# A change to a kernel

A Trainium2 kernel in raw Bass. Each change is traced through the code before it is run; then its result is given, and at the end why.

## The inputs

From the reference program:

~~~python
kernel_name = 'mk_dlrm_tower_d1_rec_r8_bd6c0c'
~~~

The reference program's inputs, by name, type and shape:

~~~text
dense_ctx: float32 [2048, 16]
ids: int32 [2048, 40]
tbl_0: float32 [1250, 32]
tbl_1: float32 [125000, 32]
tbl_2: float32 [125000, 32]
tbl_3: float32 [1000, 32]
tbl_4: float32 [1250, 32]
tbl_5: float32 [12500, 32]
tbl_6: float32 [12500, 32]
tbl_7: float32 [12500, 32]
tbl_8: float32 [1250, 32]
tbl_9: float32 [1250, 32]
tbl_10: float32 [12500, 32]
tbl_11: float32 [125000, 32]
tbl_12: float32 [1250, 32]
tbl_13: float32 [1000, 32]
tbl_14: float32 [1250, 32]
tbl_15: float32 [1250, 32]
tbl_16: float32 [125000, 32]
tbl_17: float32 [1000, 32]
tbl_18: float32 [1250, 32]
tbl_19: float32 [12500, 32]
tbl_20: float32 [12500, 32]
tbl_21: float32 [1000, 32]
tbl_22: float32 [12500, 32]
tbl_23: float32 [12500, 32]
tbl_24: float32 [1000, 32]
tbl_25: float32 [1250, 32]
tbl_26: float32 [1000, 32]
tbl_27: float32 [12500, 32]
tbl_28: float32 [12500, 32]
tbl_29: float32 [1250, 32]
tbl_30: float32 [12500, 32]
tbl_31: float32 [1000, 32]
tbl_32: float32 [125000, 32]
tbl_33: float32 [1250, 32]
tbl_34: float32 [1000, 32]
tbl_35: float32 [1000, 32]
tbl_36: float32 [1250, 32]
tbl_37: float32 [1250, 32]
tbl_38: float32 [1250, 32]
tbl_39: float32 [1000, 32]
W_top1: float32 [796, 512]
b_top1: float32 [512]
W_top2: float32 [512, 256]
b_top2: float32 [256]
W_top3: float32 [256, 1]
L0_rec_W: float32 [780, 32, 32]
~~~

## The kernel

This version passes the check below. Lines that stand in the diff are not repeated here, as marked.

~~~python
from contextlib import ExitStack
import numpy as np
import concourse.bass as bass
from concourse import mybir
B, F, D = 2048, 40, 32
P = 128
NB = 256
G = B // NB
T = NB // P
FC = P // D
C = F // FC
PARTS = 4
NCTX = 16
N1, N2 = 512, 256
M1, M2 = N1 // P, N2 // P
UNITS = [(ci, cj) for cj in range(C) for ci in range(cj + 1)]
NU = len(UNITS)
START = [c * (c + 1) // 2 for c in range(C + 1)]
UPB = 8
NZ = (NU + 1 + UPB - 1) // UPB
SLOTS = 5
SPLITS = 5
TILES = 2 * C + FC * (NU - C)
# ... lines 24 to 33 stand in the diff
    full = u - cj
    return 2 * cj + q if ci == cj else 2 * C + FC * full + q
def split_of(u):
    return tile_of(u, 0) // (FC * SU)
def fields_of(u, q, s):
    ci, cj = UNITS[u]
    if ci == cj:
        return FC * cj + (s + 1 + q) % FC, FC * cj + s
    return FC * ci + q, FC * cj + s
# ... lines 43 to 56 stand in the diff
        def ps(name, shape, dt):
# ... lines 58 to 75 stand in the diff
        ctx_t = sb("ctx_t", [P, NB], F32)
        w1_s = sb("w1_s", [P, NZ, N1], F32)
        w2_s = sb("w2_s", [P, M1, N2], F32)
        w3_s = sb("w3_s", [P, M2], F32)
        b1_s = sb("b1_s", [P, M1], F32)
        b2_s = sb("b2_s", [P, M2], F32)
        h1 = sb("h1", [P, M1, NB], F32)
        h2 = sb("h2", [P, M2, NB], F32)
        y_s = sb("y_s", [1, NB], F32)
# ... lines 85 to 93 stand in the diff
        gathered = [sem(f"gathered{s}") for s in range(SLOTS)]
# ... lines 95 to 107 stand in the diff
        y_ready = sem("y_ready")
        multiplied = sem("multiplied")
        reduced = sem("reduced")
        ctx_added = sem("ctx_added")
        z_copied = sem("z_copied")
        ctx_loaded = sem("ctx_loaded")
# ... lines 114 to 120 stand in the diff
                pool.wait_ge(ids_ready[c], g * 16 + 16)
                if not first or c >= SLOTS:
                    pool.wait_ge(transposed, g * C + (c - SLOTS + 1))
                pool.sem_inc(chunk_begun, 1)
                for t in range(T):
                    for f in range(FC):
                        k = t * FC + f
                        pool.indirect_dma_start(
                            out=rows[:, slot, t, f * D:(f + 1) * D], out_offset=None,
                            in_=tables[FC * c + f],
                            in_offset=bass.IndirectOffsetOnAxis(ap=idx[:, c, k:k + 1], axis=0),
                        ).then_inc(gathered[slot], 16)
        def gathered_value(g, c):
            per = 16 * T * FC
            return g * (per * C // SLOTS) + per * (c // SLOTS + 1)
        @block.gpsimd
        def _(pool):
            gather_group(pool, 0, True)
            with pool.Fori(1, G) as g:
                gather_group(pool, g, False)
        @block.sync
# ... lines 142 to 155 stand in the diff
                sp.wait_ge(gathered[c % SLOTS], gathered_value(g, c))
                sp.dma_start(idx[:, c, :], ids[:, bass.ds(g + 1, 1), c, :].rearrange("p a k -> p (a k)")).then_inc(ids_ready[c], 16)
            def load_ctx(g):
                sp.dma_start(ctx_t[0:NCTX, :], ctx[:, bass.ds(g * NB, NB)]).then_inc(ctx_loaded, 16)
# ... lines 160 to 178 stand in the diff
            sp.dma_start(w3_s[:, :], w3).then_inc(mlp_weights, 16)
            sp.dma_start(b1_s[:, :], b1).then_inc(mlp_weights, 16)
            sp.dma_start(b2_s[:, :], b2).then_inc(mlp_weights, 16)
            for c in range(C // 2, C):
                reload_ids(0, c)
            with sp.Fori(1, G - 1) as g:
                sp.wait_ge(ctx_added, g)
                load_ctx(g)
                for c in range(C // 2):
                    reload_ids(g, c)
                store_y(g - 1, bank_x_uses(g) + Y_USES)
                for c in range(C // 2, C):
                    reload_ids(g, c)
# ... lines 192 to 222 stand in the diff
            if ci == 0:
                v.wait_ge(stack_ready, g * C + (cj + 1))
            v.wait_ge(y_ready, g * NU + (p + 1))
            if p >= 2:
                v.wait_ge(reduced, g * NU + (p - 1))
            elif p == 0 and not first:
                v.wait_ge(reduced, g * NU)
            nc.vector.tensor_tensor(
# ... lines 231 to 278 stand in the diff
                a.wait_ge(multiplied, g * NU + START[c - SLOTS + 1])
            elif not young:
                a.wait_ge(multiplied, g * NU - NU + START[c + C - SLOTS + 1])
            nc.scalar.activation(x_chunk[:, c % SLOTS, :], p_x[:, 0:NB], ACT.Copy).then_inc(bank_x_read, 1)
            if not young:
# ... lines 284 to 295 stand in the diff
                nc.scalar.activation(h1[:, i, :], p_x[:, 0:NB], ACT.Relu,
                                     bias=b1_s[:, i:i + 1]).then_inc(bank_x_read, 1)
            elif i < M1 + M2:
                m = i - M1
                nc.scalar.activation(h2[:, m, :], p_x[:, 0:NB], ACT.Relu,
                                     bias=b2_s[:, m:m + 1]).then_inc(bank_x_read, 1)
            else:
# ... lines 303 to 340 stand in the diff
            scalar_group(a, G - 1, last=True)
            for i in range(PIECES):
                piece_out(a, G - 1, i, False)
        def transpose_chunk(t, n, c, bank_uses, young):
            t.wait_ge(x_low, n + 1)
            if not (young and c == 0):
# ... lines 347 to 359 stand in the diff
                t.wait_ge(stack_ready, g * C + (cj + 1))
            if first and (p == 0 or split_of(p) > max(split_of(u) for u in range(p))):
                t.wait_ge(s_placed[split_of(p)], N_PLACED)
            if p >= 2:
                t.wait_ge(multiplied, g * NU + (p - 1))
            elif p == 0 and not first:
                t.wait_ge(multiplied, g * NU)
            for q in range(n_tiles(p)):
# ... lines 368 to 383 stand in the diff
            if m == 0 and k >= 2:
                t.wait_ge(z_copied, g * NZ + (k - 1))
            elif p == 0 and not first:
                t.wait_ge(z_copied, g * NZ)
            t.wait_ge(multiplied, g * NU + (p + 1))
            for q in range(n_tiles(p)):
                begin = not any(n_tiles(u) > q for u in range(UPB * k, p))
                end = k < NZ - 1 and not any(n_tiles(u) > q for u in range(p + 1, UPB * (k + 1)))
                last = nc.tensor.matmul(p_z[D * q:D * q + D, k % 2, 0:NB], sel_s[:, m, :],
                                        prod[:, p % 2, q, :], start=begin, stop=end)
            last.then_inc(reduced, 1)
        def add_ctx(t, g):
            t.wait_ge(ctx_loaded, g * 16 + 16)
            for q in range(FC):
                last = nc.tensor.matmul(p_z[D * q:D * q + D, (NZ - 1) % 2, 0:NB], selc_s[:, q, :], ctx_t[:, :],
                                        start=False, stop=True)
            last.then_inc(ctx_added, 1)
        def dense_piece(t, g, i, bank_uses):
            if i == 0:
                t.wait_ge(z_copied, g * NZ + NZ)
            t.wait_ge(bank_x_read, bank_uses)
            if i < M1:
                for k in range(NZ):
                    last = nc.tensor.matmul(p_x[:, 0:NB], w1_s[:, k, i * P:(i + 1) * P], z[:, k, :],
                                            start=k == 0, stop=k == NZ - 1)
            elif i < M1 + M2:
                m = i - M1
                for k in range(M1):
                    last = nc.tensor.matmul(p_x[:, 0:NB], w2_s[:, k, m * P:(m + 1) * P], h1[:, k, :],
                                            start=k == 0, stop=k == M1 - 1)
            else:
                for k in range(M2):
                    last = nc.tensor.matmul(p_x[0:1, 0:NB], w3_s[:, k:k + 1], h2[:, k, :],
                                            start=k == 0, stop=k == M2 - 1)
            last.then_inc(piece_done, 1)
# ... lines 419 to 430 stand in the diff
                interact(t, g, p, first)
            reduce(t, g, NU - 2, first)
            reduce(t, g, NU - 1, first)
            add_ctx(t, g)
# ... lines 435 to 446 stand in the diff
            t.wait_ge(mlp_weights, 16 * 5)
            with t.Fori(1, G - 1) as g:
                tensor_group(t, g)
            uses = tensor_group(t, G - 1, last=True)
            for i in range(PIECES):
                dense_piece(t, G - 1, i, uses + i)
def _layouts():
    pair_of = {}
    for i in range(F):
        for j in range(i + 1, F):
            pair_of[i, j] = pair_of[j, i] = len(pair_of) // 2
    tile_pairs = np.zeros((TILES, FC), np.int64)
    z_pair = np.full(NZ * P, -1, np.int64)
    seen = set()
    for u in range(NU):
        for q in range(n_tiles(u)):
            for s in range(FC):
                pair = pair_of[fields_of(u, q, s)]
                tile_pairs[tile_of(u, q), s] = pair
                if pair not in seen:
                    seen.add(pair)
                    z_pair[(u // UPB) * P + D * q + FC * (u % UPB) + s] = pair
    for r in range(NCTX):
        z_pair[(NU // UPB) * P + D * (r // FC) + FC * (NU % UPB) + r % FC] = F * (F - 1) // 2 + r
    sel = np.zeros((P, UPB, D), np.float32)
    for s in range(FC):
        for m in range(UPB):
            sel[D * s:D * s + D, m, FC * m + s] = 1
# ... lines 475 to 485 stand in the diff
    w = w.reshape(CU, FC, FC, D, D)
    w1 = np.zeros((NZ * P, N1), np.float32)
    w1[z_pair >= 0] = a["W_top1"][z_pair[z_pair >= 0]]
    arrays = {
        "ids_in": ids,
        "ctx_in": a["dense_ctx"].T,
        "w_in": w.transpose(1, 3, 0, 2, 4).reshape(P, CU, P),
        "wt_in": w.transpose(1, 4, 0, 2, 3).reshape(P, CU, P),
        "w1_in": w1.reshape(NZ, P, N1).transpose(1, 0, 2),
        "b1_in": a["b_top1"].reshape(M1, P).T,
        "w2_in": a["W_top2"].reshape(M1, P, N2).transpose(1, 0, 2),
        "b2_in": a["b_top2"].reshape(M2, P).T,
# ... lines 498 to 503 stand in the diff
    arrays = {k: np.ascontiguousarray(v) for k, v in {**arrays, **tables}.items()}
    nc = bacc.Bacc("TRN2", target_bir_lowering=False, num_devices=1)
    aps = {k: nc.dram_tensor(k, v.shape, mybir.dt.from_np(v.dtype), kind="ExternalInput").ap()
# ... lines 507 to 513 stand in the diff
~~~

## The check

Each version is built for the chip and then run in the instruction-level simulator with its race detector on. The run must end, and the outputs must be finite and agree with the reference within bounds. A version can fail by a data race, a semaphore race, a deadlock, NaN or inf, wrong values, a read of memory that it has not written, or a refusal by the build. The simulator fills memory that was never written with NaN and refuses most reads of bytes that still belong to an earlier tile. The race detector takes semaphore waits and drains, with what follows from them, as order. Queue order serves between TensorE's matmuls and transposes, except in the row-tile case below; on another engine it does not order a compute instruction's write after an earlier compute instruction's read, whatever the distance. It also counts as data races, when nothing orders them, two engines on one PSUM bank and 32-partition quadrant, reads included; two matmuls from different row tiles of one tiling mode into one bank and quadrant; and two Pool instructions in which different Q7 cores both read or both write the same 16 partitions, the cores being counted from each operand's start partition. A wait on an engine's compute instruction covers its earlier compute instructions. Most reads of SBUF or PSUM bytes last written under another tensor's name are refused, padding included.

## Change 1, to the kernel above

~~~diff
--- before.py
+++ after.py
@@ -24,10 +24,18 @@
 CU = TILES // FC
 SU = CU // SPLITS
 PIECES = M1 + M2 + 1
-F32, BF16, I32, U32 = mybir.dt.float32, mybir.dt.bfloat16, mybir.dt.int32, mybir.dt.uint32
+NS = 16
+EXPONENT = 0x7F800000
+TINY = 2.0 ** -60
+X_EXP, S_EXP = 13, 12
+F32, F16, BF16 = mybir.dt.float32, mybir.dt.float16, mybir.dt.bfloat16
+I32, U32 = mybir.dt.int32, mybir.dt.uint32
+AX = mybir.AxisListType
 ALU, ACT = mybir.AluOpType, mybir.ActivationFunctionType
-LEAD_H, LEAD_R, LEAD_L, LEAD_T = 6, 5, 4, 3
-PIECE_AT = {1: 0, 2: 1, 4: 2, 5: 3, 6: 4, 8: 5, 9: 6}
+LEAD_S, LEAD_L, LEAD_T = 6, 4, 3
+PIECE_AT = {1: 0, 2: 1, 4: 2, 5: 3, 9: 4, 10: 5, 11: 6}
+TURN_AT = {UPB * k + 6: k for k in range(NZ - 1)} | {49: NZ - 1}
+UNDO_AT = {UPB * k + 8 - (k > 0): k for k in range(NZ - 1)} | {50: NZ - 1}
 SPLIT_AT = {-6: 0, -5: 1, 1: 2, 7: 3, 18: 4}
 def tile_of(u, q):
     ci, cj = UNITS[u]
@@ -43,14 +51,21 @@
 def n_tiles(u):
     return 2 if UNITS[u][0] == UNITS[u][1] else FC
 EARLY = sum(START[c] < LEAD_T for c in range(C))
-Y_USES = PIECES + sum(0 <= START[c] - LEAD_T <= max(PIECE_AT) for c in range(C))
-def bank_x_uses(g):
-    return g * (C + PIECES) + (EARLY - PIECES)
 def chunks_at(p, lead):
     own = [(c, False) for c in range(C) if START[c] - lead == p]
     nxt = [(c, True) for c in range(C) if START[c] - lead + NU == p]
     return own + nxt
-def build(nc, ids, ctx, w, wt, w1, b1, w2, b2, w3, sel, selc, eyef, tables, out):
+def bank_x_steps(p, first=False, last=False):
+    steps = [("chunk", c, nxt) for c, nxt in chunks_at(p, LEAD_T) if not (nxt and last)]
+    steps += [("turn", TURN_AT[p], False)] if p in TURN_AT else []
+    steps += [("undo", UNDO_AT[p], False)] if p in UNDO_AT else []
+    steps += [("dense", PIECE_AT[p], False)] if p in PIECE_AT and not first else []
+    return steps
+USES = sum(len(bank_x_steps(p)) for p in range(NU))
+Y_USES = sum(len(bank_x_steps(p)) for p in range(max(PIECE_AT) + 1))
+def bank_x_uses(g):
+    return g * USES + (EARLY - PIECES)
+def build(nc, ids, ctx, w, wt, w1, b1, w2, b2, w3, sel, selc, sel_undo, undo_rows, eyef, tables, out):
     with ExitStack() as stack:
         def sb(name, shape, dt):
             return stack.enter_context(nc.sbuf_tensor(name, shape, dt))
@@ -58,18 +73,30 @@
             return stack.enter_context(nc.psum_tensor(name, shape, dt))
         def sem(name):
             return stack.enter_context(nc.semaphore(name))
-        s_first = sb("s_first", [P, TILES, P], BF16)
-        s_second = sb("s_second", [P, TILES, P], BF16)
-        w_sum = sb("w_sum", [P, SU, P], F32)
-        w_swapped = sb("w_swapped", [P, SU, P], F32)
-        s_h = sb("s_h", [P, 2, SU, P], BF16)
-        s_m = sb("s_m", [P, 2, SU, P], BF16)
-        s_l = sb("s_l", [P, 2, SU, P], BF16)
+        s_parts = sb("s_parts", [P, TILES, P], F16)
+        w_sum = sb("w_sum", [P, CU, P], F32)
+        w_swapped = sb("w_swapped", [P, CU, P], F32)
+        s_h = sb("s_h", [P, 2, SU, P], F16)
+        s_l = sb("s_l", [P, 2, SU, P], F16)
+        w_max = sb("w_max", [P, SPLITS + 1], F32)
+        w_max_all = sb("w_max_all", [1, 3], F32)
+        ones = sb("ones", [1, P], F32)
+        s_power = sb("s_power", [P, 1], F32)
+        s_scale = sb("s_scale", [P, 1], F32)
+        undo_rows_s = sb("undo_rows_s", [NS, 2], F32)
+        undo_scale = sb("undo_scale", [NS, 1], F32)
+        sel_undo_f = sb("sel_undo_f", [NS, NZ, P], F32)
+        sel_undo_s = sb("sel_undo_s", [NS, NZ, P], BF16)
+        x_max = sb("x_max", [P, 2, T], F32)
+        x_clamped = sb("x_clamped", [P, 2, T], F32)
+        x_power = sb("x_power", [P, T, NS], F32)
+        x_scale = sb("x_scale", [P, 2, T], F32)
+        powers_t = sb("powers_t", [NS, NB], BF16)
+        undo = sb("undo", [P, 2, NB], F32)
         idx = sb("idx", [P, C, T * FC], I32)
         rows = sb("rows", [P, SLOTS, T, P], F32)
-        parts = sb("parts", [P, 2, T * FC, PARTS, D], BF16)
-        rest = sb("rest", [P, 2, T * FC, D], F32)
-        x_stack = sb("x_stack", [P, F, NB], BF16)
+        parts = sb("parts", [P, 2, T, FC, 2, D], F16)
+        x_stack = sb("x_stack", [P, F, NB], F16)
         x_chunk = sb("x_chunk", [P, SLOTS, NB], F32)
         prod = sb("prod", [P, 2, FC, NB], F32)
         z = sb("z", [P, NZ, NB], F32)
@@ -85,9 +112,9 @@
         sel_s = sb("sel_s", [P, UPB, D], F32)
         selc_s = sb("selc_s", [P, FC, D], F32)
         eye_f = sb("eye_f", [P, P], F32)
-        eye_b = sb("eye_b", [P, P], BF16)
+        eye_h = sb("eye_h", [P, P], F16)
         p_y = ps("p_y", [P, 2, FC, NB], F32)
-        p_stack = ps("p_stack", [P, FC, NB], BF16)
+        p_stack = ps("p_stack", [P, FC, NB], F16)
         p_x = ps("p_x", [P, 512], F32)
         p_z = ps("p_z", [P, 2, 512], F32)
         ids_ready = [sem(f"ids_ready{c}") for c in range(C)]
@@ -95,13 +122,19 @@
         chunk_begun = sem("chunk_begun")
         consts = sem("consts")
         mlp_weights = sem("mlp_weights")
-        w_loaded = sem("w_loaded")
-        s_summed, s_high, s_rest, s_mid, s_parts = (sem(n) for n in
-                                                    ("s_summed", "s_high", "s_rest", "s_mid", "s_parts"))
+        w_loaded = [sem(f"w_loaded{k}") for k in range(SPLITS)]
+        wt_loaded = [sem(f"wt_loaded{k}") for k in range(SPLITS)]
+        w_maxed, w_turned, w_power_known, s_power_out, s_scaled = (
+            sem(n) for n in ("w_maxed", "w_turned", "w_power_known", "s_power_out", "s_scaled"))
+        s_summed, s_high, s_low = (sem(n) for n in ("s_summed", "s_high", "s_low"))
+        vector_step = sem("vector_step")
         s_placed = [sem(f"s_placed{k}") for k in range(SPLITS)]
         zeroed = sem("zeroed")
         eye_cast = sem("eye_cast")
-        x_high, x_rest, x_mid, x_low = (sem(n) for n in ("x_high", "x_rest", "x_mid", "x_low"))
+        x_maxed, x_scaled, x_high, x_low = (sem(n) for n in ("x_maxed", "x_scaled", "x_high", "x_low"))
+        x_clamp, x_powered = sem("x_clamp"), sem("x_powered")
+        turned, powers_copied, undo_made, undo_copied, undo_cast = (
+            sem(n) for n in ("turned", "powers_copied", "undo_made", "undo_copied", "undo_cast"))
         transposed = sem("transposed")
         stack_ready = sem("stack_ready")
         bank_x_read = sem("bank_x_read")
@@ -114,7 +147,7 @@
         piece_done = sem("piece_done")
         y_stored = sem("y_stored")
         block = stack.enter_context(nc.Block())
-        N_PLACED = 16 * 6 * FC
+        N_PLACED = 16 * PARTS * FC
         def gather_group(pool, g, first):
             for c in range(C):
                 slot = c % SLOTS
@@ -142,14 +175,10 @@
         def _(sp):
             for c in range(C):
                 sp.dma_start(idx[:, c, :], ids[:, 0, c, :]).then_inc(ids_ready[c], 16)
-            def load_w(k):
-                sp.dma_start(w_sum[:, :, :], w[:, k * SU:(k + 1) * SU, :]).then_inc(w_loaded, 16)
-                sp.dma_start(w_swapped[:, :, :], wt[:, k * SU:(k + 1) * SU, :]).then_inc(w_loaded, 16)
             def place(k):
                 for q in range(FC):
-                    for dst, row, src in ((s_first, 0, s_h), (s_first, 1, s_h), (s_first, 2, s_h),
-                                          (s_first, 3, s_m), (s_second, 0, s_l), (s_second, 1, s_m)):
-                        tiles = dst[D * row:D * row + D, FC * SU * k:FC * SU * (k + 1), :]
+                    for row, src in enumerate((s_h, s_h, s_l, s_l)):
+                        tiles = s_parts[D * row:D * row + D, FC * SU * k:FC * SU * (k + 1), :]
                         sp.dma_start(tiles.rearrange("p (u q) n -> p u q n", q=FC)[:, :, q, :],
                                      src[D * q:D * q + D, k % 2, :, :]).then_inc(s_placed[k], 16)
             def reload_ids(g, c):
@@ -160,19 +189,24 @@
             def store_y(g, uses):
                 sp.wait_ge(bank_x_read, uses)
                 sp.dma_start(out[:, bass.ds(g * NB, NB)], y_s[:, :]).then_inc(y_stored, 16)
-            load_w(0)
+            for k in range(SPLITS):
+                sp.dma_start(w_sum[:, k * SU:(k + 1) * SU, :],
+                             w[:, k * SU:(k + 1) * SU, :]).then_inc(w_loaded[k], 16)
             sp.dma_start(eye_f[:, :], eyef).then_inc(consts, 16)
             sp.dma_start(sel_s[:, :, :], sel).then_inc(consts, 16)
             sp.dma_start(selc_s[:, :, :], selc).then_inc(consts, 16)
+            sp.dma_start(sel_undo_f[:, :, :], sel_undo).then_inc(consts, 16)
+            sp.dma_start(undo_rows_s[:, :], undo_rows).then_inc(consts, 16)
+            for k in range(SPLITS):
+                sp.dma_start(w_swapped[:, k * SU:(k + 1) * SU, :],
+                             wt[:, k * SU:(k + 1) * SU, :]).then_inc(wt_loaded[k], 16)
             sp.wait_ge(zeroed, 1)
             load_ctx(0)
             for k in range(SPLITS):
-                sp.wait_ge(s_parts, k + 1)
-                if k + 1 < SPLITS:
-                    load_w(k + 1)
                 if k == SPLITS - 1:
                     for c in range(C // 2):
                         reload_ids(0, c)
+                sp.wait_ge(s_low, k + 1)
                 place(k)
             sp.dma_start(w1_s[:, :, :], w1).then_inc(mlp_weights, 16)
             sp.dma_start(w2_s[:, :, :], w2).then_inc(mlp_weights, 16)
@@ -192,31 +226,81 @@
             sp.wait_ge(ctx_added, G - 1)
             load_ctx(G - 1)
             store_y(G - 2, bank_x_uses(G - 1) + Y_USES)
-            store_y(G - 1, G * (C + PIECES))
+            store_y(G - 1, G * USES)
             sp.wait_ge(y_stored, 16 * G)
+        steps = [0]
+        def in_turn(v, instruction):
+            steps[0] += 1
+            instruction.then_inc(vector_step, 1)
+            v.wait_ge(vector_step, steps[0])
+        def s_scale_step(v):
+            for k in range(SPLITS):
+                v.wait_ge(w_loaded[k], 16)
+                in_turn(v, nc.vector.tensor_reduce(w_max[:, k:k + 1],
+                                                   w_sum[:, k * SU:(k + 1) * SU, :].rearrange("p t n -> p (t n)"),
+                                                   AX.X, ALU.max, apply_absolute_value=True))
+            nc.vector.tensor_reduce(w_max[:, SPLITS:SPLITS + 1], w_max[:, 0:SPLITS], AX.X,
+                                    ALU.max).then_inc(w_maxed, 1)
+            v.wait_ge(w_turned, 1)
+            in_turn(v, nc.vector.tensor_reduce(w_max_all[:, 0:1], p_z[0:1, 1, 0:P], AX.X, ALU.max))
+            in_turn(v, nc.vector.tensor_scalar(w_max_all[:, 1:2], w_max_all[:, 0:1], TINY, None, ALU.max))
+            nc.vector.tensor_scalar(w_max_all[:, 2:3].bitcast(I32), w_max_all[:, 1:2].bitcast(I32),
+                                    EXPONENT, None, ALU.bitwise_and).then_inc(w_power_known, 1)
+            v.wait_ge(s_power_out, 1)
+            in_turn(v, nc.vector.tensor_copy(s_power[:, :], p_z[:, 1, 256:257]))
+            nc.vector.tensor_scalar(s_scale[:, :].bitcast(I32), s_power[:, :].bitcast(I32), -1.0,
+                                    float((254 + S_EXP) << 23), ALU.mult, ALU.add).then_inc(s_scaled, 1)
+            v.wait_ge(consts, 16 * 5)
+            in_turn(v, nc.vector.scalar_tensor_tensor(undo_scale[:, :], undo_rows_s[:, 0:1], s_power[0:NS, 0:1],
+                                                      undo_rows_s[:, 1:2], ALU.mult, ALU.add))
+            nc.vector.tensor_scalar(sel_undo_s[:, :, :], sel_undo_f[:, :, :], undo_scale[:, 0:1], None,
+                                    ALU.mult).then_inc(undo_cast, 1)
         def split_s_vector(v, k):
-            nc.vector.memset(s_second[2 * D:P, FC * SU * k:FC * SU * (k + 1), :]
-                             .rearrange("p t n -> p (t n)").bitcast(U32), 0).then_inc(zeroed, 1)
-            v.wait_ge(w_loaded, 32 * (k + 1))
-            nc.vector.tensor_tensor(w_sum[:, :, :], w_sum[:, :, :], w_swapped[:, :, :],
+            piece = slice(k * SU, (k + 1) * SU)
+            v.wait_ge(wt_loaded[k], 16)
+            nc.vector.tensor_tensor(w_sum[:, piece, :], w_sum[:, piece, :], w_swapped[:, piece, :],
                                     ALU.add).then_inc(s_summed, 1)
             v.wait_ge(s_high, k + 1)
-            nc.vector.tensor_tensor(w_sum[:, :, :], w_sum[:, :, :], s_h[:, k % 2, :, :],
-                                    ALU.subtract).then_inc(s_rest, 1)
-            v.wait_ge(s_mid, k + 1)
             if k >= 2:
                 v.wait_ge(s_placed[k - 2], N_PLACED)
-            nc.vector.tensor_tensor(s_l[:, k % 2, :, :], w_sum[:, :, :], s_m[:, k % 2, :, :],
-                                    ALU.subtract).then_inc(s_parts, 1)
-        def x_rest_step(v, n, c):
+            nc.vector.scalar_tensor_tensor(
+                s_l[:, k % 2, :, :].rearrange("p t n -> p (t n)"),
+                w_sum[:, piece, :].rearrange("p t n -> p (t n)"), s_scale[:, 0:1],
+                s_h[:, k % 2, :, :].rearrange("p t n -> p (t n)"), ALU.mult, ALU.subtract).then_inc(s_low, 1)
+        def x_scale_step(v, g, n, c, young, turns):
+            v.wait_ge(gathered[c % SLOTS], gathered_value(g, c))
+            if not (young and c < 2):
+                v.wait_ge(x_low, n - 1)
+            nc.vector.tensor_reduce(x_max[:, c % 2, :], rows[:, c % SLOTS, :, :], AX.X, ALU.max,
+                                    apply_absolute_value=True).then_inc(x_maxed, 1)
+            v.wait_ge(x_maxed, n + 1)
+            nc.vector.tensor_scalar(x_clamped[:, c % 2, :], x_max[:, c % 2, :], TINY, None,
+                                    ALU.max).then_inc(x_clamp, 1)
+            v.wait_ge(x_clamp, n + 1)
+            if turns is not None:
+                v.wait_ge(turned, turns)
+            nc.vector.tensor_scalar(x_power[:, :, c].bitcast(I32), x_clamped[:, c % 2, :].bitcast(I32),
+                                    EXPONENT, None, ALU.bitwise_and).then_inc(x_powered, 1)
+            v.wait_ge(x_powered, n + 1)
+            nc.vector.tensor_scalar(x_scale[:, c % 2, :].bitcast(I32), x_power[:, :, c].bitcast(I32), -1.0,
+                                    float((254 + X_EXP) << 23), ALU.mult, ALU.add).then_inc(x_scaled, 1)
+        def x_low_step(v, n, c):
             v.wait_ge(x_high, n + 1)
-            nc.vector.tensor_tensor(rest[:, c % 2, :, :],
-                                    rows[:, c % SLOTS, :, :].rearrange("p t (f d) -> p (t f) d", f=FC),
-                                    parts[:, c % 2, :, 0, :], ALU.subtract).then_inc(x_rest, 1)
-        def x_low_step(v, n, c):
-            v.wait_ge(x_mid, n + 1)
-            nc.vector.tensor_tensor(parts[:, c % 2, :, 2, :], rest[:, c % 2, :, :], parts[:, c % 2, :, 1, :],
-                                    ALU.subtract).then_inc(x_low, 1)
+            for t in range(T):
+                last = nc.vector.scalar_tensor_tensor(
+                    parts[:, c % 2, t, :, 1, :], rows[:, c % SLOTS, t, :].rearrange("p (f d) -> p f d", f=FC),
+                    x_scale[:, c % 2, t:t + 1], parts[:, c % 2, t, :, 0, :], ALU.mult, ALU.subtract)
+            last.then_inc(x_low, 1)
+        def z_out(v, g, k, first):
+            v.wait_ge(undo_copied, g * NZ + (k + 1))
+            if k < NZ - 1:
+                v.wait_ge(reduced, g * NU + UPB * (k + 1))
+            else:
+                v.wait_ge(ctx_added, g + 1)
+            if k == 0 and not first:
+                v.wait_ge(piece_done, g * PIECES - PIECES + M1)
+            nc.vector.tensor_tensor(z[:, k, :], p_z[:, k % 2, 0:NB], undo[:, k % 2, :],
+                                    ALU.mult).then_inc(z_copied, 1)
         def product(v, g, p, first):
             ci, cj = UNITS[p]
             nt = n_tiles(p)
@@ -231,48 +315,58 @@
                 prod[:, p % 2, 0:nt, :], p_y[:, p % 2, 0:nt, :],
                 x_chunk[:, cj % SLOTS, :].unsqueeze(1).broadcast_to([P, nt, NB]),
                 ALU.mult).then_inc(multiplied, 1)
-        def vector_prepare(v, g, p, last):
+        def turns_before(g, p):
+            k = sum(at < p for at in TURN_AT)
+            return g * NZ + k if k or not isinstance(g, int) or g else None
+        def vector_prepare(v, g, p, first, last):
             for c, nxt in chunks_at(p, LEAD_L):
                 if not (nxt and last):
                     x_low_step(v, (g + 1) * C + c if nxt else g * C + c, c)
-            for c, nxt in chunks_at(p, LEAD_R):
+            for c, nxt in chunks_at(p, LEAD_S):
                 if not (nxt and last):
-                    x_rest_step(v, (g + 1) * C + c if nxt else g * C + c, c)
+                    gg = g + 1 if nxt else g
+                    x_scale_step(v, gg, gg * C + c, c, first and not nxt, turns_before(g, p))
         def vector_group(v, g, first=False, last=False):
             for p in range(NU):
                 if first and p in SPLIT_AT:
                     split_s_vector(v, SPLIT_AT[p])
-                vector_prepare(v, g, p, last)
+                vector_prepare(v, g, p, first, last)
                 product(v, g, p, first)
+                if p % UPB == 1 and p > UPB:
+                    z_out(v, g, p // UPB - 1, first)
+            z_out(v, g, NZ - 1, first)
         @block.vector
         def _(v):
             nc.vector.memset(ctx_t[:, :], 0.0).then_inc(zeroed, 1)
-            for p in range(-LEAD_H, 0):
+            nc.vector.memset(x_power[:, :, :], 1.0).then_inc(zeroed, 1)
+            nc.vector.memset(ones[:, :], 1.0).then_inc(zeroed, 1)
+            v.wait_ge(zeroed, 3)
+            s_scale_step(v)
+            for p in range(-LEAD_S, 0):
                 if p in SPLIT_AT:
                     split_s_vector(v, SPLIT_AT[p])
-                vector_prepare(v, 0, p, False)
+                vector_prepare(v, 0, p, True, False)
             vector_group(v, 0, first=True)
             with v.Fori(1, G - 1) as g:
                 vector_group(v, g)
             vector_group(v, G - 1, last=True)
         def split_s_scalar(a, k):
             a.wait_ge(s_summed, k + 1)
+            if k == 0:
+                a.wait_ge(s_scaled, 1)
             if k >= 2:
                 a.wait_ge(s_placed[k - 2], N_PLACED)
-            nc.scalar.activation(s_h[:, k % 2, :, :], w_sum[:, :, :], ACT.Copy).then_inc(s_high, 1)
-            a.wait_ge(s_rest, k + 1)
-            nc.scalar.activation(s_m[:, k % 2, :, :], w_sum[:, :, :], ACT.Copy).then_inc(s_mid, 1)
-        def x_high_step(a, g, n, c, young):
-            a.wait_ge(gathered[c % SLOTS], gathered_value(g, c))
+            nc.scalar.activation(s_h[:, k % 2, :, :], w_sum[:, k * SU:(k + 1) * SU, :], ACT.Copy,
+                                 scale=s_scale[:, 0:1]).then_inc(s_high, 1)
+        def x_high_step(a, n, c, young):
+            a.wait_ge(x_scaled, n + 1)
             if not (young and c < 2):
                 a.wait_ge(transposed, n - 1)
-            nc.scalar.activation(
-                parts[:, c % 2, :, 0:PARTS:PARTS - 1, :],
-                rows[:, c % SLOTS, :, :].rearrange("p t (f d) -> p (t f) d", f=FC)
-                .unsqueeze(2).broadcast_to([P, T * FC, 2, D]), ACT.Copy).then_inc(x_high, 1)
-        def x_mid_step(a, n, c):
-            a.wait_ge(x_rest, n + 1)
-            nc.scalar.activation(parts[:, c % 2, :, 1, :], rest[:, c % 2, :, :], ACT.Copy).then_inc(x_mid, 1)
+            for t in range(T):
+                last = nc.scalar.activation(parts[:, c % 2, t, :, 0, :],
+                                            rows[:, c % SLOTS, t, :].rearrange("p (f d) -> p f d", f=FC),
+                                            ACT.Copy, scale=x_scale[:, c % 2, t:t + 1])
+            last.then_inc(x_high, 1)
         def transposed_out(a, g, n, c, young):
             a.wait_ge(transposed, n + 1)
             if c >= SLOTS:
@@ -284,12 +378,14 @@
                 a.wait_ge(y_ready, g * NU - NU + START[C - 1] + c + 1)
             nc.scalar.activation(x_stack[:, FC * c:FC * (c + 1), :], p_stack[:, :, :],
                                  ACT.Copy).then_inc(stack_ready, 1)
-        def z_out(a, g, k):
-            if k < NZ - 1:
-                a.wait_ge(reduced, g * NU + UPB * (k + 1))
-            else:
-                a.wait_ge(ctx_added, g + 1)
-            nc.scalar.activation(z[:, k, :], p_z[:, k % 2, 0:NB], ACT.Copy).then_inc(z_copied, 1)
+        def powers_out(a, g, k):
+            a.wait_ge(turned, g * NZ + (k + 1))
+            nc.scalar.activation(powers_t[:, :], p_x[0:NS, 0:NB], ACT.Copy).then_inc(bank_x_read, 1)
+        def undo_out(a, g, k, first):
+            a.wait_ge(undo_made, g * NZ + (k + 1))
+            if not (first and k < 2):
+                a.wait_ge(z_copied, g * NZ + (k - 1))
+            nc.scalar.activation(undo[:, k % 2, :], p_x[:, 0:NB], ACT.Copy).then_inc(bank_x_read, 1)
         def piece_out(a, g, i, young):
             a.wait_ge(piece_done, g * PIECES + (i + 1))
             if i < M1:
@@ -303,38 +399,28 @@
                 if not young:
                     a.wait_ge(y_stored, g * 16)
                 nc.scalar.activation(y_s[:, :], p_x[0:1, 0:NB], ACT.Copy).then_inc(bank_x_read, 1)
-        def scalar_prepare(a, g, p, first, last):
-            for c, nxt in chunks_at(p, LEAD_T):
-                if not (nxt and last):
-                    gg = g + 1 if nxt else g
-                    transposed_out(a, gg, gg * C + c, c, first and not nxt)
-            for c, nxt in chunks_at(p, LEAD_R):
-                if not (nxt and last):
-                    x_mid_step(a, (g + 1) * C + c if nxt else g * C + c, c)
-            for c, nxt in chunks_at(p, LEAD_H):
-                if not (nxt and last):
-                    gg = g + 1 if nxt else g
-                    x_high_step(a, gg, gg * C + c, c, first and not nxt)
-        def scalar_group(a, g, first=False, last=False, second=False):
-            for p in range(NU):
+        def scalar_group(a, g, first=False, last=False, positions=range(NU)):
+            for p in positions:
                 if first and p in SPLIT_AT:
                     split_s_scalar(a, SPLIT_AT[p])
-                scalar_prepare(a, g, p, first, last)
-                if not first and p in PIECE_AT:
-                    piece_out(a, g - 1, PIECE_AT[p], False)
-                for k in range(NZ - 1):
-                    if p == UPB * k + UPB + 1:
-                        z_out(a, g, k)
-            z_out(a, g, NZ - 1)
+                for kind, i, nxt in bank_x_steps(p, first, last):
+                    if kind == "chunk":
+                        gg = g + 1 if nxt else g
+                        transposed_out(a, gg, gg * C + i, i, first and not nxt)
+                    elif kind == "turn":
+                        powers_out(a, g, i)
+                    elif kind == "undo":
+                        undo_out(a, g, i, first)
+                    else:
+                        piece_out(a, g - 1, i, False)
+                for c, nxt in chunks_at(p, LEAD_S):
+                    if not (nxt and last):
+                        x_high_step(a, (g + 1) * C + c if nxt else g * C + c, c, first and not nxt)
         @block.scalar
         def _(a):
-            a.wait_ge(consts, 48)
-            nc.scalar.activation(eye_b[:, :], eye_f[:, :], ACT.Copy).then_inc(eye_cast, 1)
-            for p in range(-LEAD_H, 0):
-                if p in SPLIT_AT:
-                    split_s_scalar(a, SPLIT_AT[p])
-                scalar_prepare(a, 0, p, True, False)
-            scalar_group(a, 0, first=True)
+            a.wait_ge(consts, 16 * 5)
+            nc.scalar.activation(eye_h[:, :], eye_f[:, :], ACT.Copy).then_inc(eye_cast, 1)
+            scalar_group(a, 0, first=True, positions=range(-LEAD_S, NU))
             a.wait_ge(mlp_weights, 16 * 5)
             with a.Fori(1, G - 1) as g:
                 scalar_group(a, g)
@@ -347,13 +433,27 @@
                 t.wait_ge(stack_ready, n)
                 t.wait_ge(bank_x_read, bank_uses)
             for s in range(T):
+                nc.tensor.transpose(p_x[:, s * P:(s + 1) * P], rows[:, c % SLOTS, s, :], eye_f[:, :])
+            for s in range(T):
                 for f in range(FC):
-                    nc.tensor.transpose(p_stack[:, f, s * P:(s + 1) * P],
-                                        parts[:, c % 2, s * FC + f, :, :].rearrange("p a d -> p (a d)"),
-                                        eye_b[:, :])
+                    for half in range(0, P, 2 * D):
+                        last = nc.tensor.transpose(p_stack[half:half + 2 * D, f, s * P:(s + 1) * P],
+                                                   parts[:, c % 2, s, f, :, :].rearrange("p a d -> p (a d)"),
+                                                   eye_h[:, :])
+            last.then_inc(transposed, 1)
+        def turn_powers(t, g, p, bank_uses):
+            done = sum(START[c] - LEAD_S <= p for c in range(C))
+            early = sum(START[c] - LEAD_S + NU <= p for c in range(C))
+            t.wait_ge(x_powered, g * C + (done + early))
+            t.wait_ge(bank_x_read, bank_uses)
             for s in range(T):
-                last = nc.tensor.transpose(p_x[:, s * P:(s + 1) * P], rows[:, c % SLOTS, s, :], eye_f[:, :])
-            last.then_inc(transposed, 1)
+                last = nc.tensor.matmul(p_x[0:NS, s * P:(s + 1) * P], x_power[:, s, :], eye_f[:, :],
+                                        start=True, stop=True)
+            last.then_inc(turned, 1)
+        def lay_out_undo(t, k, bank_uses):
+            t.wait_ge(bank_x_read, bank_uses)
+            nc.tensor.matmul(p_x[:, 0:NB], sel_undo_s[:, k, :], powers_t[:, :],
+                             start=True, stop=True).then_inc(undo_made, 1)
         def interact(t, g, p, first):
             ci, cj = UNITS[p]
             if ci == 0:
@@ -368,16 +468,13 @@
                 tile = tile_of(p, q)
                 if ci != cj:
                     x_i = x_stack[:, FC * ci + q, :]
-                    nc.tensor.matmul(p_y[:, p % 2, q, :], s_first[:, tile, :], x_i, start=True, stop=False)
-                    last = nc.tensor.matmul(p_y[:, p % 2, q, :], s_second[:, tile, :], x_i,
-                                            start=False, stop=True)
+                    last = nc.tensor.matmul(p_y[:, p % 2, q, :], s_parts[:, tile, :], x_i,
+                                            start=True, stop=True)
                 else:
-                    for weights, begin in ((s_first, True), (s_second, False)):
-                        for s in range(FC):
-                            x_i = x_stack[:, fields_of(p, q, s)[0], :]
-                            last = nc.tensor.matmul(p_y[D * s:D * s + D, p % 2, q, :],
-                                                    weights[:, tile, D * s:D * s + D], x_i,
-                                                    start=begin, stop=not begin)
+                    for s in range(FC):
+                        x_i = x_stack[:, fields_of(p, q, s)[0], :]
+                        last = nc.tensor.matmul(p_y[D * s:D * s + D, p % 2, q, :],
+                                                s_parts[:, tile, D * s:D * s + D], x_i, start=True, stop=True)
             last.then_inc(y_ready, 1)
         def reduce(t, g, p, first):
             k, m = p // UPB, p % UPB
@@ -419,12 +516,15 @@
         def tensor_group(t, g, first=False, last=False):
             uses = EARLY if first else bank_x_uses(g)
             for p in range(NU):
-                for c, nxt in chunks_at(p, LEAD_T):
-                    if not (nxt and last):
-                        transpose_chunk(t, (g + 1) * C + c if nxt else g * C + c, c, uses, False)
-                        uses = uses + 1
-                if not first and p in PIECE_AT:
-                    dense_piece(t, g - 1, PIECE_AT[p], uses)
+                for kind, i, nxt in bank_x_steps(p, first, last):
+                    if kind == "chunk":
+                        transpose_chunk(t, (g + 1) * C + i if nxt else g * C + i, i, uses, False)
+                    elif kind == "turn":
+                        turn_powers(t, g, p, uses)
+                    elif kind == "undo":
+                        lay_out_undo(t, i, uses)
+                    else:
+                        dense_piece(t, g - 1, i, uses)
                     uses = uses + 1
                 if p >= 2:
                     reduce(t, g, p - 2, first)
@@ -435,12 +535,18 @@
             return uses
         @block.tensor
         def _(t):
-            t.wait_ge(consts, 48)
+            t.wait_ge(consts, 16 * 5)
+            t.wait_ge(w_maxed, 1)
+            nc.tensor.matmul(p_z[0:1, 1, 0:P], w_max[:, SPLITS:SPLITS + 1], eye_f[:, :],
+                             start=True, stop=True).then_inc(w_turned, 1)
+            t.wait_ge(w_power_known, 1)
+            nc.tensor.matmul(p_z[:, 1, 256:257], ones[:, :], w_max_all[:, 2:3],
+                             start=True, stop=True).then_inc(s_power_out, 1)
             t.wait_ge(eye_cast, 1)
-            t.wait_ge(zeroed, 2)
+            t.wait_ge(undo_cast, 1)
             uses = 0
-            for p in range(-LEAD_H, 0):
-                for c, _nxt in chunks_at(p, LEAD_T):
+            for p in range(-LEAD_S, 0):
+                for _kind, c, _nxt in bank_x_steps(p, first=True):
                     transpose_chunk(t, c, c, uses, True)
                     uses += 1
             tensor_group(t, 0, first=True)
@@ -475,11 +581,20 @@
     selc = np.zeros((P, FC, D), np.float32)
     for r in range(NCTX):
         selc[r, r // FC, FC * (NU % UPB) + r % FC] = 1
-    return tile_pairs, z_pair, sel, selc
+    sel_undo = np.zeros((NS, NZ, P), np.float32)
+    for u in range(NU):
+        for q in range(FC):
+            first = D * q + FC * (u % UPB)
+            sel_undo[UNITS[u][0], u // UPB, first:first + FC] = 1
+            sel_undo[C, NU // UPB, D * q + FC * (NU % UPB):D * q + FC * (NU % UPB) + FC] = 1
+    undo_rows = np.zeros((NS, 2), np.float32)
+    undo_rows[:C, 0] = 2.0 ** -(X_EXP + S_EXP)
+    undo_rows[C:, 1] = 1
+    return tile_pairs, z_pair, sel, selc, sel_undo, undo_rows
 def kernel(**inputs):
     import concourse.bacc as bacc
     from concourse.bass_utils import run_bass_kernel_spmd
-    tile_pairs, z_pair, sel, selc = _layouts()
+    tile_pairs, z_pair, sel, selc, sel_undo, undo_rows = _layouts()
     a = {k: np.asarray(v) for k, v in inputs.items()}
     ids = a["ids"].reshape(G, T, P, C, FC).transpose(2, 0, 3, 1, 4).reshape(P, G, C, T * FC)
     w = a["L0_rec_W"][tile_pairs]
@@ -498,6 +613,8 @@
         "w3_in": a["W_top3"].reshape(M2, P).T,
         "sel_in": sel,
         "selc_in": selc,
+        "sel_undo_in": sel_undo,
+        "undo_rows_in": undo_rows,
         "eye_in": np.eye(P, dtype=np.float32),
     }
     tables = {f"table{f}_in": a[f"tbl_{f}"] for f in range(F)}
@@ -507,7 +624,8 @@
            for k, v in arrays.items()}
     out = nc.dram_tensor("y_out", (1, B), F32, kind="ExternalOutput").ap()
     build(nc, aps["ids_in"], aps["ctx_in"], aps["w_in"], aps["wt_in"], aps["w1_in"], aps["b1_in"],
-          aps["w2_in"], aps["b2_in"], aps["w3_in"], aps["sel_in"], aps["selc_in"], aps["eye_in"],
+          aps["w2_in"], aps["b2_in"], aps["w3_in"], aps["sel_in"], aps["selc_in"], aps["sel_undo_in"],
+          aps["undo_rows_in"], aps["eye_in"],
           [aps[f"table{f}_in"] for f in range(F)], out)
     r = run_bass_kernel_spmd(nc, [arrays], core_ids=[0])
     return r.results[0]["y_out"].reshape(B, 1)
~~~

### Trace

1. Hunks in order.
- Constants: F16, NS=16, `TURN_AT`, `UNDO_AT`, LEAD_S=6, LEAD_L=4, LEAD_T=3. `bank_x_steps` now schedules chunks, turns, undos and dense pieces on bank `p_x`.
- SBUF: `s_first/s_second` become `s_parts` in F16. Added are `w_max`, `s_power`, `s_scale`, `sel_undo_*`, `x_power`, `powers_t`, `undo` and others; `p_stack` becomes F16.
- Semaphores: `w_loaded[k]`, `wt_loaded[k]`, `x_powered`, `turned`, `undo_made`, `undo_copied` and others. `N_PLACED` uses PARTS=4.
- Sync: `w` and `wt` load in five pieces, there are five `consts` DMAs, and placing waits on `s_low`.
- Vector: `s_scale_step`, the split, `x_scale_step`, `x_low_step`, and `z_out` moved over from Scalar.
- Scalar: scaled copies, `powers_out`, `undo_out`.
- Tensor: half transposes, `turn_powers`, `lay_out_undo`, one matmul per tile, and two startup matmuls in `p_z` bank 1.
- Host: `sel_undo`, `undo_rows`.

2. Constants. C=10, NU=55, START = 0,1,3,6,10,15,21,28,36,45,55, NZ=7, TILES=200, CU=50, SU=10, PIECES=7. Turns fall at p=6,14,22,30,38,46,49 and undos at 8,15,23,31,39,47,50. `z_out` on Vector fires at p=9,17,...,49 for k=0..5, and at the group end for k=6.

3. Space. Large items in bytes per partition: `s_parts` 51200, `w_sum` and `w_swapped` 51200, `x_stack` 20480, `w1_s` 14336, `s_h` and `s_l` 10240, `prod` 8192, `z` 7168. With all the rest the total is near 198.7 thousand, against about 212,800 usable. PSUM is 4+1+1+2 = 8 banks. Both fit.

4. Startup scale. Each `w_max` column that the last reduce reads is written through `in_turn`, which waits on its own increment, so the last reduce reads finished columns. `w_maxed` releases the matmul into `p_z[0:1, 1, 0:P]`, and `w_turned` releases the Vector read. `w_power_known` then releases the `ones` matmul, and `s_power_out` the copy. Tensor and Vector are therefore never in bank 1 together. `consts` reaches 80 from five DMAs, which matches the waits of `16 * 5`. `ones` is memset and covered by `v.wait_ge(zeroed, 3)` before the matmul chain starts. This closes.

5. Scale arithmetic. `x_power` bits are e<<23 and `x_scale` bits are (267-e)<<23. Both are multiples of 2^23 and exact in fp32, and TINY gives e>=67, so the result stays at or below 200<<23, which fits int32. Scaled x stays under 2^14. The sum of `w` and `wt` is under four times the power, so scaled S also stays under 2^14. Both fit F16. The undo factor 2^-25 * s_power * x_power is the inverse of both scales. The context row uses column 10 of `x_power`, memset to 1.0, and `undo_rows[C:, 1] = 1`. Values agree.

6. Parts. Rows of `s_parts` are h,h,l,l. `p_stack` halves at 0 and 64 each hold (h,l). The four products hh, hl, lh and ll are all formed. Four sources times FC DMAs times 16 equals `N_PLACED`.

7. `x_scale` reuse. Could chunk n overwrite `x_scale[:, c % 2]` while chunk n-2 still needs it? `v.wait_ge(x_low, n - 1)` covers `x_low` of chunk n-2, which itself waited on its `x_high`. Closed. `parts` is protected by `a.wait_ge(transposed, n - 1)`.

8. `powers_t`. The undo matmul waits `bank_x_read >= uses`, and that count includes the preceding `powers_out` increment. The next `powers_out` waits on a later `turned`, which Tensor raises after the undo matmul. Closed.

9. `undo` and `z_out`. The consumer is `v.wait_ge(undo_copied, g * NZ + (k + 1))`. For g=0, k=0 that needs `undo_copied >= 1`. Which instruction raises it? `undo_out` ends with `nc.scalar.activation(undo[:, k % 2, :], p_x[:, 0:NB], ACT.Copy).then_inc(bank_x_read, 1)`, which raises `bank_x_read` only. `powers_out` also raises `bank_x_read`, and `lay_out_undo` raises `undo_made`. `undo_copied` otherwise appears only in its creation line. The name is new in this change, so unchanged omitted lines cannot raise it. The semaphore stays at 0.

10. Consequence on the first trip. Vector issues the products for p=0..9, then enters `z_out(v, 0, 0, True)` and waits for 1 with the value at 0. Vector never issues product 10. Tensor reaches `t.wait_ge(multiplied, g * NU + (p - 1))` for p=11, which needs 10 products. Products 0..9 supply 10, so that unit passes. At p=11 it next runs `reduce` of unit 9, which needs `multiplied >= 10`, met as well. At p=12 the wait is for 11, which never comes. Scalar then stops on later `transposed` or `turned` values, and Sync stops on `ctx_added`. This is a hang on every schedule, because no queue reorders past such a wait.

11. `turn_powers` in the last group. At p=49, `done` is 10, and `early` counts START[0]-6+55 = 49 <= 49, so it is 1. For g=7 the wait is `x_powered >= 81`. Vector skips next-group chunks there through `if not (nxt and last)`, so the total is 8*10 = 80. This is a second wait that can never be met, reached only if step 9 were absent. In middle groups the early chunk 0 power is harmless, since block 6 holds units 48..54 with ci 3..9.

12. Does a race come before the stall? `p_x` accesses alternate between Tensor and Scalar through `bank_x_read` and through `transposed`, `turned` or `undo_made`. `p_y` alternates through `y_ready` and `multiplied`. `p_z` bank 0 is read by Vector only after the stalled wait. The startup use of bank 1 is finished before `undo_cast`, which Tensor waits on ahead of any `reduce`. The split writes `s_l` only after `s_placed[k - 2]`, and `s_h` on Scalar has the same wait. Nothing unordered shows before p=9.

13. Weighing. The missing increment of `undo_copied` is certain and is met first, in group 0 at p=9. The wait for 81 is certain too but later. The forecast is a deadlock, with Vector stuck in its first `z_out`.

Verdict before the run: it deadlocks (chance of passing: 2 in 100).

### Result

The version deadlocked.

~~~text
DeadlockException: Deadlock detected!
simulate(): machine quiescent with 5 timeline(s) still parked — deadlock:
  The program has branches, so an instruction said to be still to come may never run.
  Core 0: DVE is stuck at I-1010 (EventSemaphore, just before kernel.py:302): undo_copied (Sem153) is 0 and must be >= 1. Nothing found on this core adds to it.
  Core 0: ACT is stuck at I-2121 (EventSemaphore, just before kernel.py:376): transposed (Sem155) is 5 and must be >= 6. PE I-2862 (Matmult, kernel.py:440) would add 1, but comes 18 instructions after I-2844, where PE is stuck; 24 more instructions would add to it.
  Core 0: PL is stuck at I-332 (EventSemaphore, just before kernel.py:161): transposed (Sem155) is 5 and must be >= 6. PE I-2862 (Matmult, kernel.py:440) would add 1, but comes 18 instructions after I-2844, where PE is stuck; 24 more instructions would add to it.
  Core 0: PE is stuck at I-2844 (EventSemaphore, just before kernel.py:436): x_low (Sem147) is 5 and must be >= 6. DVE I-1018 (TensorScalarPtr, kernel.py:290) would add 1, but comes 5 instructions after I-1010, where DVE is stuck; 24 more instructions would add to it.
  Core 0: SP is stuck at I-726 (DMACopy, kernel.py:182): s_low (Sem135) is 4 and must be >= 5. DVE I-1061 (TensorScalarPtr, kernel.py:266) would add 1, but comes 32 instructions after I-1010, where DVE is stuck.
~~~

## Trying a fix

Step 9 of the trace found it: DVE's wait at kernel.py:302 wants `undo_copied` >= 1, and `undo_out` raises only `bank_x_read`, so the wait now takes that count. Step 11's 81 against 80 in `turn_powers` is mended too.

~~~diff
--- before.py
+++ after.py
@@ -66,4 +66,9 @@
 def bank_x_uses(g):
     return g * USES + (EARLY - PIECES)
+def undo_uses(g, k, first):
+    at = next(p for p in UNDO_AT if UNDO_AT[p] == k)
+    before = sum(len(bank_x_steps(p, first)) for p in range(at))
+    own = bank_x_steps(at, first).index(("undo", k, False)) + 1
+    return (EARLY if first else bank_x_uses(g)) + (before + own)
 def build(nc, ids, ctx, w, wt, w1, b1, w2, b2, w3, sel, selc, sel_undo, undo_rows, eyef, tables, out):
     with ExitStack() as stack:
@@ -293,5 +298,5 @@
             last.then_inc(x_low, 1)
         def z_out(v, g, k, first):
-            v.wait_ge(undo_copied, g * NZ + (k + 1))
+            v.wait_ge(bank_x_read, undo_uses(g, k, first))
             if k < NZ - 1:
                 v.wait_ge(reduced, g * NU + UPB * (k + 1))
@@ -442,7 +447,7 @@
                                                    eye_h[:, :])
             last.then_inc(transposed, 1)
-        def turn_powers(t, g, p, bank_uses):
+        def turn_powers(t, g, p, bank_uses, last_group):
             done = sum(START[c] - LEAD_S <= p for c in range(C))
-            early = sum(START[c] - LEAD_S + NU <= p for c in range(C))
+            early = 0 if last_group else sum(START[c] - LEAD_S + NU <= p for c in range(C))
             t.wait_ge(x_powered, g * C + (done + early))
             t.wait_ge(bank_x_read, bank_uses)
@@ -521,5 +526,5 @@
                         transpose_chunk(t, (g + 1) * C + i if nxt else g * C + i, i, uses, False)
                     elif kind == "turn":
-                        turn_powers(t, g, p, uses)
+                        turn_powers(t, g, p, uses, last)
                     elif kind == "undo":
                         lay_out_undo(t, i, uses)
~~~

Scalar raises `bank_x_read` once per step in order, so the first `z_out` waits for 2 + 4 + 1 = 7, the count that `undo_out` 0 itself supplies. The last group's final turn now waits for 80. Reuse of `undo` is held by `z_copied`. No space is added. The remaining risk is a value bound or a race in groups that never ran before; the orders recounted there hold, so a pass is likely. Chance of passing: 82 in 100.

The patched version passed the check.

The run confirms the two mends together, under the simulator only, since the patched version was not run on a chip. It cures the fault: `z_out` waits for the count that its own `undo_out` brings, so no more order than the read of `undo` needs, and no overlap is given up. The `turn_powers` hunk is not proven alone, as the failing run stopped in group 0. `undo_copied` and `powers_copied` stay created and unused.

## Why change 1 failed

The rule comes from the code: a wait needs an instruction that raises its semaphore. Before the change there was no `undo` buffer, and Scalar's own `z_out` waited on `reduced` or `ctx_added`, which Tensor raises. A chip would hang as well: the Trainium skill's page "Debugging Trainium Hangs" lists unsatisfiable semaphore waits as a cause. The failing version was not run on one.

The trace in hindsight. Step 9 decided it, and its inference about omitted lines is settled by the message. Step 10 is false in the followers. "Scalar then stops ... and Sync stops on `ctx_added`": SP waits for `s_low` >= 5. "At p=12 the wait is for 11": Tensor stops earlier in p=12, at `x_low` >= 6, because chunk 5's `x_low` belongs to p=15-4=11 on Vector and its transpose to p=15-3=12. "At p=11 it next runs `reduce`": `reduce` of unit 9 precedes `interact` of 11. Pool, parked at `transposed` >= 6, is left out. Step 1's "one matmul per tile" holds only where `ci != cj`: a diagonal tile takes FC matmuls. Step 11 recounts correctly; the failing run stopped before it, and the patched version sets `early` to 0 in the last group.

To carry over. When a change adds a semaphore for a new producer and consumer, find the instruction that raises it before reading its wait values. Where groups share a count formula, recompute it for the last group, which skips the next group's work.
